# A change to a kernel

A Trainium2 kernel in Tile for eight cores. Each change is traced through the code before it is run; then its result is given, and at the end why.

## The inputs

From the reference program:

~~~python
kernel_name = 'mk_adaln_d1_jaxref_r4_faec64'
~~~

The reference program's inputs, by name, type and shape, before any split over the cores:

~~~text
L0_attn_x: bfloat16 [4, 1024, 1024]
L0_attn_wq_w: bfloat16 [1024, 1024]
L0_attn_wq_b: bfloat16 [1024]
L0_attn_wk_w: bfloat16 [1024, 256]
L0_attn_wk_b: bfloat16 [256]
L0_attn_wv_w: bfloat16 [1024, 256]
L0_attn_wv_b: bfloat16 [256]
L0_attn_wo_w: bfloat16 [1024, 1024]
L0_attn_wo_b: bfloat16 [1024]
L0_ffn_router_w: bfloat16 [4, 1024]
L0_ffn_A: bfloat16 [4, 16, 1024]
L0_ffn_B: bfloat16 [4, 1024, 16]
L0_c: bfloat16 [4, 1024]
L0_wmod: bfloat16 [1024, 6144]
~~~

## The kernel

This version passes the check below.

~~~python
import contextlib
import math
import numpy as np
import concourse.bass as bass
import concourse.tile as tile
from concourse import mybir
from concourse.libnrt import PhysicalAddress, get_dma_mask_from_physical, logical_to_physical_core_id
F32 = mybir.dt.float32
F16 = mybir.dt.float16
BF16 = mybir.dt.bfloat16
ALU = mybir.AluOpType
AF = mybir.ActivationFunctionType
AX = mybir.AxisListType
PSUM = bass.MemoryType.PSUM
EXP_SHIFT = -72.0
CHUNKS = [(0, 256), (256, 128), (384, 128)]
ENGINES_SAME, ENGINES_CROSS = 16, 8
SYNC_DEP = mybir.DependencyInfo(mybir.DependencyClass.Sync, mybir.DependencyReason.DATA)
def input_shard_spec():
    return {"L0_attn_x": (("core_a", "core_b"), "hbm", None)}
def _peer(arm, rank):
    phys = logical_to_physical_core_id(arm.logical - arm.logical % 8 + rank, arm.node_id_4)
    me = int(arm) % 128
    pa = PhysicalAddress.from_phys(phys, node_id=arm.node_id_4)
    mask = get_dma_mask_from_physical(me, phys)
    return {"pid": pa.pnc, "routing_id": pa.rid, "dma_engine_mask": mask}, bin(mask).count("1")
class Jobs:
    def __init__(self):
        self.queue, self.now, self.credit = [], 0, 0.0
    def add(self, name, gen, behind=None):
        self.queue.append([name, gen, 0, behind])
    def ready(self, job):
        return job[2] <= self.now and not any(j[0] == job[3] for j in self.queue)
    def advance(self, job):
        try:
            size, wait, held = next(job[1])
        except StopIteration:
            self.queue.remove(job)
            return 0.0, False
        job[2] = self.now + wait
        if held:
            self.queue.remove(job)
            self.queue.insert(0, job)
            job[2] = self.now
        self.held = held
        return size, held
    held = False
    def spend(self, credit):
        self.now += 1
        self.credit = min(self.credit, 0.0) + credit
        while self.credit > 0:
            job = next((j for j in self.queue if self.ready(j)), None)
            if job is None:
                return
            size, held = self.advance(job)
            self.credit -= size
            if size and not held:
                self.credit = min(self.credit, 0.0)
    def finish(self, name):
        while any(j[0] == name for j in self.queue):
            job = self.queue[0] if self.held else next(j for j in self.queue if j[0] == name)
            self.advance(job)
    def drain(self):
        while self.queue:
            self.now += 1
            for job in list(self.queue):
                if job in self.queue and self.ready(job):
                    while self.advance(job)[1]:
                        pass
def kernel(tc, ins, outs):
    nc = tc.nc
    x, wmod, cin = ins["L0_attn_x"], ins["L0_wmod"], ins["L0_c"]
    wq, wk, wv, wo = (ins["L0_attn_w%s_w" % k] for k in "qkvo")
    bq, bk, bv, bo = (ins["L0_attn_w%s_b" % k] for k in "qkvo")
    router, A, B = ins["L0_ffn_router_w"], ins["L0_ffn_A"], ins["L0_ffn_B"]
    out = outs[0][:, :, :].rearrange("b s d -> (b s) d")
    groups = [list(range(8))]
    pool_only = [mybir.EngineType.Pool]
    in_order = {mybir.EngineType.PE, mybir.EngineType.Activation, mybir.EngineType.DVE}
    pid = nc.partition_id()
    batch = pid // 2
    def after(inst, *earlier):
        for e in earlier:
            tc.add_manual_dep(inst.ins, e.ins.name, SYNC_DEP, reason="keeps the DMA queues free for the exchange")
    with (
        tc.sbuf_pool(name="cst", bufs=1) as cst,
        tc.sbuf_pool(name="wrk", bufs=3) as wrk,
        tc.sbuf_pool(name="ppool", bufs=10) as ppool,
        tc.tile_pool(name="psS", bufs=3, space=PSUM) as psS,
        tc.tile_pool(name="psO", bufs=1, space=PSUM) as psO,
        tc.tile_pool(name="psM", bufs=1, space=PSUM) as psM,
        tc.tile_pool(name="dram", bufs=1, space=bass.MemoryType.DRAM) as dram,
        contextlib.ExitStack() as stack,
    ):
        nc.scalar.preload_act_table_set("natural_log_exp_and_others")
        csb = cst.tile([32, 128], BF16, name="csb")
        nc.sync.dma_start(csb[:], cin[:, :].rearrange("b (c p) -> (b c) p", p=128))
        ident_d = nc.inline_tensor(np.eye(128, dtype=np.float32))
        identf = cst.tile([128, 128], F32, name="identf")
        nc.scalar.dma_start(identf[:], ident_d[:])
        xs = cst.tile([128, 4, 1024], BF16, name="xs")
        xrows = x[0].rearrange("(t p) d -> p t d", p=128)
        wmA = cst.tile([128, 8, 256], BF16, name="wmA")
        wmB = cst.tile([128, 8, 512], BF16, name="wmB")
        wmv = wmod[:, :].rearrange("(c p) n -> p c n", p=128)
        for t in range(2):
            nc.sync.dma_start(xs[:, t], xrows[:, t])
        nc.sync.dma_start(wmA[:], wmv[:, :, bass.ds(pid * 256, 256)])
        for t in range(2, 4):
            nc.sync.dma_start(xs[:, t], xrows[:, t])
        wks = cst.tile([128, 8, 256], BF16, name="wks")
        nc.sync.dma_start(wks[:], wk[:, :].rearrange("(c p) n -> p c n", p=128))
        brow = cst.tile([10, 128], BF16, name="brow")
        for i in range(2):
            nc.gpsimd.dma_start(
                brow[4 * i : 4 * i + 4, :].rearrange("g (j d) -> g j d", j=4),
                bq[512 * i : 512 * i + 512].rearrange("(j f d) -> f j d", j=4, f=4),
            )
        nc.gpsimd.dma_start(brow[8:10, :], bk[:].rearrange("(g p) -> g p", p=128))
        bvb = cst.tile([128, 256], BF16, name="bvb")
        nc.gpsimd.dma_start(bvb[:], bv[:].unsqueeze(0).to_broadcast([128, 256]))
        mallA = cst.tile([128, 8, 8], F32, name="mallA")
        mallB = cst.tile([128, 8, 16], F32, name="mallB")
        KT = [cst.tile([128, 2, 512], F16, name="KT%d" % k) for k in range(2)]
        V = [[cst.tile([128, 4, 4, 33], F16, name="V%d%d" % (k, i)) for i in range(2)] for k in range(2)]
        land = dram.tile([3, 8, 128, 1024], BF16, name="land")
        last = cst.tile([128, 2, 8, 512], BF16, name="last")
        cc = stack.enter_context(tc.collective(
            replica_groups=groups, sems=11,
            shared_outs=[mallA[:], mallB[:], KT[1][:], V[1][0][:], V[1][1][:], land[:], last[:]],
        ))
        s_mod, s_k, s_v, s_y = cc.sems[0:2], cc.sems[2:4], cc.sems[4:6], cc.sems[6:11]
        stack.enter_context(tc.manual_schedule(engines=in_order))
        epsv = cst.tile([128, 1], F32, name="epsv")
        nc.vector.memset(epsv[:], 1e-5)
        sil = cst.tile([32, 128], F32, name="sil")
        nc.vector.tensor_scalar(sil[:], csb[:], -80.0, -1.0, ALU.max, ALU.mult)
        nc.scalar.activation(sil[:], sil[:], AF.Exp)
        nc.scalar.activation(sil[:], sil[:], AF.Ln, bias=1.0)
        nc.scalar.activation(sil[:], sil[:], AF.Exp, scale=-1.0)
        ident = cst.tile([128, 128], F16, name="ident")
        nc.vector.tensor_copy(ident[:], identf[:])
        identb = cst.tile([128, 128], BF16, name="identb")
        nc.vector.tensor_copy(identb[:], identf[:])
        silh = cst.tile([32, 128], F16, name="silh")
        nc.vector.tensor_mul(silh[:], sil[:], csb[:])
        tp = psM.tile([128, 32], F16, tag="m", name="tp")
        nc.tensor.transpose(tp[:], silh[:], ident[0:32, 0:32])
        silT = cst.tile([128, 4, 8], F16, name="silT")
        modA = cst.tile([128, 16], F32, name="modA")
        modB = cst.tile([128, 32], F32, name="modB")
        def modulation(wm, nb, mall, sem, mod):
            mps = psM.tile([128, nb, 4], F32, tag="m", name="mps")
            for c in range(8):
                for j in range(nb):
                    nc.tensor.matmul(
                        mps[:, j, :], wm[:, c, j * 128 : (j + 1) * 128], silT[:, :, c],
                        start=(c == 0 and j == 0), stop=(c == 7 and j == nb - 1),
                    )
            yield
            mloc = cst.tile([128, nb * 4], F32, name="mloc%d" % nb)
            evacs["mod%d" % nb] = nc.vector.tensor_copy(mloc[:], mps[:].rearrange("p j b -> p (j b)"))
            inc = cc.remote_dma_broadcast_einops(mall[:], mloc[:], remote_sem=sem, repeat="R p f -> S p R f")
            cc.wait_inc(sem, inc, acquire=[mall[:]])
            yield
            nc.vector.tensor_copy(
                mod[:], mall[:].rearrange("p r (j b) -> p (r j) b", b=4)[:, :, bass.ds(batch, 1)].rearrange("p n b -> p (n b)")
            )
            yield
        evacs = {}
        sa, ca = modA[:, 0:8], modA[:, 8:16]
        ga, sb, cb, gb = (modB[:, 8 * v : 8 * v + 8] for v in range(4))
        first_mod = modulation(wmA, 2, mallA, s_mod[0], modA)
        hT = [cst.tile([128, 512], F16, name="hT%d" % c) for c in range(8)]
        xh = cst.tile([128, 4, 1024], F16, name="xh", tag="xh_osb")
        tps = [psS.tile([128, 4, 512], F16, tag="s", name="tps%d" % k) for k in range(2)]
        warm = psO.tile([128, 512], F32, tag="o", name="warm")
        stats = [cst.tile([128, 12], F32, name="st%d" % t) for t in range(4)]
        mvs = [cst.tile([128, 4], F32, name="mv%d" % t) for t in range(4)]
        def ln_stats(t):
            nc.vector.bn_stats(stats[t][:, 0:6], xs[:, t, 0:512])
            nc.vector.bn_stats(stats[t][:, 6:12], xs[:, t, 512:1024])
            nc.vector.bn_aggr(mvs[t][:, 0:2], stats[t][:])
            nc.scalar.activation(mvs[t][:, 2:3], mvs[t][:, 1:2], AF.Ln, bias=epsv[:])
            nc.scalar.activation(mvs[t][:, 2:3], mvs[t][:, 2:3], AF.Exp, scale=-0.5)
        def ln_apply(t, on_act):
            mean, rstd, nmr = mvs[t][:, 0:1], mvs[t][:, 2:3], mvs[t][:, 3:4]
            if on_act:
                nc.vector.scalar_tensor_tensor(nmr, mean, -1.0, rstd, ALU.mult, ALU.mult)
                nc.scalar.activation(xh[:, t], xs[:, t], AF.Identity, bias=nmr, scale=rstd)
            else:
                nc.vector.tensor_scalar(xh[:, t], xs[:, t], mean, rstd, ALU.subtract, ALU.mult)
        def turn(t):
            for c in range(8):
                nc.tensor.transpose(tps[c // 4][:, c % 4, t * 128 : (t + 1) * 128], xh[:, t, c * 128 : (c + 1) * 128], ident[:])
        def warm_up(t, n):
            for k in range(n):
                nc.tensor.matmul(warm[:], identb[:], xs[:, t, 0:512], start=True, stop=True)
        bps = psM.tile([128, 10], BF16, tag="m", name="bps")
        bcol = cst.tile([128, 10], F32, name="bcol")
        ln_stats(0)
        nc.vector.tensor_copy(silT[:].rearrange("p b c -> p (b c)"), tp[:])
        warm_up(0, 5)
        ln_stats(1)
        ln_apply(0, True)
        next(first_mod)
        next(first_mod)
        ln_apply(1, True)
        turn(0)
        ln_stats(2)
        turn(1)
        ln_apply(2, True)
        ln_stats(3)
        warm_up(1, 1)
        nc.tensor.transpose(bps[:], brow[:], identb[0:10, 0:10])
        nc.vector.tensor_copy(bcol[:], bps[:])
        next(first_mod)
        nc.vector.tensor_scalar_add(ca, ca, 1.0)
        ln_apply(3, False)
        turn(2)
        warm_up(2, 1)
        turn(3)
        for c in (0, 2, 1, 3, 4, 6, 5, 7):
            src = tps[c // 4][:, c % 4]
            if c % 4 < 2:
                nc.vector.tensor_scalar(hT[c][:], src, ca[:, c : c + 1], sa[:, c : c + 1], ALU.mult, ALU.add)
            else:
                nc.scalar.activation(hT[c][:], src, AF.Identity, bias=sa[:, c : c + 1], scale=ca[:, c : c + 1])
        wqs = cst.tile([128, 8, 1024], BF16, name="wqs")
        wqv = wq[:, :].rearrange("(c p) n -> p c n", p=128)
        wvs = cst.tile([128, 8, 256], BF16, name="wvs")
        after(nc.sync.dma_start(wqs[:, :, 0:512], wqv[:, :, 0:512]), evacs["mod2"])
        after(nc.sync.dma_start(wvs[:], wv[:, :].rearrange("(c p) n -> p c n", p=128)), evacs["mod2"])
        for i in range(2):
            nc.gpsimd.memset(V[0][i][:, :, :, 32:33], 1.0)
        QT = cst.tile([128, 8, 512], F16, name="QT")
        wqg = wqs[:].rearrange("p c (i j f d) -> p c i f j d", i=2, j=4, f=4)
        def send_pair(dst, src, sem):
            for arm in tc.SwitchCoreId(pool_only):
                to, n = _peer(arm, (arm.logical % 8) ^ 1)
                assert n == ENGINES_SAME
                cc.remote_dma(dst, src, remote_sem=sem, **to)
            cc.wait_inc(sem, ENGINES_SAME, acquire=[dst])
        def k_proj(i, pool, tag, split=(3,)):
            ps = pool.tile([128, 512], F32, tag=tag, name="kps")
            for n, c in enumerate((0, 2, 1, 3, 4, 6, 5, 7)):
                nc.tensor.matmul(ps[:], wks[:, c, i * 128 : (i + 1) * 128], hT[c][:], start=(n == 0), stop=(n == 7))
                if n in split:
                    yield 4.0, 0, True
            for h in range(2):
                evacs["k%d" % i] = nc.vector.tensor_scalar_add(
                    KT[0][:, i, 256 * h : 256 * h + 256], ps[:, 256 * h : 256 * h + 256], bcol[:, 8 + i : 9 + i]
                )
            send_pair(KT[1][:, i], KT[0][:, i], s_k[i])
            yield 4.0, 0, False
        ordered = {}
        def q_order(g):
            wqp = wrk.tile([128, 8, 128], BF16, name="wqp", tag="wqp", bufs=2)
            nc.vector.tensor_copy(wqp[:].rearrange("p c (j d) -> p c j d", d=32), wqg[:, :, g // 4, g % 4])
            return wqp
        def q_proj(g, pool, tag, split=(3,)):
            wqp = ordered.pop(g) if g in ordered else q_order(g)
            ps = pool.tile([128, 512], F32, tag=tag, name="qps")
            for c in range(8):
                nc.tensor.matmul(ps[:], wqp[:, c], hT[c][:], start=(c == 0), stop=(c == 7))
                if c in split:
                    yield 3.0, 0, True
            for h in range(2):
                nc.vector.tensor_scalar_add(QT[:, g, 256 * h : 256 * h + 256], ps[:, 256 * h : 256 * h + 256], bcol[:, g : g + 1])
            if g < 7:
                ordered[g + 1] = q_order(g + 1)
            yield 2.0, 0, False
        def v_proj(i, pool, tag):
            ps = pool.tile([128, 4, 4, 32], F32, tag=tag, name="vps")
            for t in range(4):
                for c in range(8):
                    nc.tensor.matmul(
                        ps[:, t].rearrange("p j d -> p (j d)"), hT[c][:, t * 128 : (t + 1) * 128], wvs[:, c, i * 128 : (i + 1) * 128],
                        start=(c == 0), stop=(c == 7),
                    )
                if t == 1:
                    yield 4.0, 0, True
            evacs["v%d" % i] = nc.vector.tensor_add(
                V[0][i][:, :, :, 0:32], ps[:],
                bvb[:, i * 128 : (i + 1) * 128].rearrange("p (j d) -> p j d", d=32).unsqueeze(1).to_broadcast([128, 4, 4, 32]),
            )
            send_pair(V[1][i][:], V[0][i][:], s_v[i])
            yield 4.0, 0, False
        for gen in (k_proj(0, psS, "s"), q_proj(0, psM, "m")):
            for _ in gen:
                pass
        wos = cst.tile([128, 8, 1024], BF16, name="wos")
        arows = cst.tile([68, 1024], BF16, name="arows")
        bsb = cst.tile([128, 8, 4, 16], BF16, name="bsb")
        bob = cst.tile([128, 1024], BF16, name="bob")
        def middle_loads():
            after(nc.sync.dma_start(wqs[:, :, 512:1024], wqv[:, :, 512:1024]), evacs["v0"])
            after(nc.sync.dma_start(wmB[:], wmv[:, :, bass.ds(2048 + pid * 512, 512)]), evacs["v0"])
            yield 0.0, 0, False
        def late_loads():
            first = nc.sync.dma_start(bob[:], bo[:].unsqueeze(0).to_broadcast([128, 1024]))
            after(first, evacs["v1"])
            wov = wo[:, :].rearrange("(cc j f d) n -> j d cc f n", cc=2, j=4, f=4)
            for j in range(4):
                for i in range(2):
                    after(nc.sync.dma_start(wos[32 * j : 32 * j + 32, 4 * i : 4 * i + 4], wov[j, :, i]), evacs["v1"])
            after(nc.sync.dma_start(arows[0:64, :], A[:, :, :].rearrange("e r d -> (e r) d")), evacs["v1"])
            after(nc.sync.dma_start(arows[64:68, :], router[:, :]), evacs["v1"])
            for e in range(4):
                after(nc.sync.dma_start(bsb[:, :, e], B[e].rearrange("(c p) r -> p c r", p=128)), evacs["v1"])
            yield 0.0, 0, False
        wog = wos[:].bitcast(F16)
        gabc = cst.tile([128, 1024], F16, name="gabc")
        gw = cst.tile([128, 1024], F32, name="gw")
        ART = cst.tile([128, 8, 68], F16, name="ART")
        ARM = cst.tile([128, 8, 68], F16, name="ARM")
        abias = cst.tile([128, 68], F32, name="abias")
        bg = cst.tile([128, 8, 64], F16, name="bg")
        BG = cst.tile([64, 1024], F16, name="BG")
        gah = cst.tile([128, 8], F16, name="gah")
        sbh = cst.tile([128, 8], F16, name="sbh")
        sgn = cst.tile([128, 8], F32, name="sgn")
        def second_modulation():
            mod = modulation(wmB, 4, mallB, s_mod[1], modB)
            next(mod)
            next(mod)
            yield 2.0, 4, False
            next(mod)
            nc.gpsimd.tensor_scalar_add(cb, cb, 1.0)
            for g_ in (ga, gb):
                nc.gpsimd.tensor_scalar(sgn[:], g_, 0.0, 2.0, ALU.is_ge, ALU.mult)
                nc.gpsimd.tensor_scalar_add(sgn[:], sgn[:], -1.0)
                nc.gpsimd.tensor_mul(g_, g_, sgn[:])
                nc.gpsimd.tensor_scalar_max(g_, g_, 0.25)
                nc.gpsimd.tensor_mul(g_, g_, sgn[:])
            nc.gpsimd.tensor_copy(gah[:], ga)
            nc.gpsimd.tensor_copy(sbh[:], sb)
            yield 0.0, 1, False
        def gates():
            for hf in range(2):
                ps = psM.tile([128, 512], F32, tag="m", name="gps")
                for k in range(4):
                    c = hf * 4 + k
                    nc.tensor.matmul(ps[:, k * 128 : (k + 1) * 128], gah[:, c : c + 1].to_broadcast([128, 128]), ident[:], start=True, stop=True)
                nc.vector.tensor_copy(gabc[:, hf * 512 : (hf + 1) * 512], ps[:])
                yield 1.0, 1, False
            nc.gpsimd.tensor_mul(gw[:], bob[:], gabc[:])
            for c in range(8):
                nc.vector.tensor_mul(wog[:, c], wos[:, c], gabc[:])
                yield 0.5, 1, False
        def ffn_weights():
            for hf in range(2):
                ps = psM.tile([128, 4, 68], BF16, tag="m", name="aps")
                for k in range(4):
                    c = hf * 4 + k
                    nc.tensor.transpose(ps[:, k], arows[:, c * 128 : (c + 1) * 128], identb[0:68, 0:68])
                nc.vector.tensor_copy(ART[:, hf * 4 : hf * 4 + 4], ps[:])
                for k in range(4):
                    c = hf * 4 + k
                    nc.vector.tensor_scalar_mul(ARM[:, c], ART[:, c], cb[:, c : c + 1])
                yield 1.0, 1, False
            ps = psM.tile([128, 68], F32, tag="m", name="abps")
            for c in range(8):
                nc.tensor.matmul(ps[:], sbh[:, c : c + 1].to_broadcast([128, 128]), ART[:, c], start=(c == 0), stop=(c == 7))
            nc.vector.tensor_copy(abias[:], ps[:])
            yield 1.0, 1, False
            for c in range(8):
                nc.vector.tensor_scalar(bg[:, c], bsb[:, c].rearrange("p e r -> p (e r)"), gb[:, c : c + 1], 4.0, ALU.mult, ALU.mult)
            yield 1.0, 1, False
            ps = psM.tile([64, 8, 128], F16, tag="m", name="bgps")
            for c in range(8):
                nc.tensor.transpose(ps[:, c], bg[:, c], ident[:])
            nc.vector.tensor_copy(BG[:], ps[:].rearrange("p c q -> p (c q)"))
            yield 2.0, 1, False
        scale = 1.0 / math.sqrt(32.0)
        osb = cst.tile([128, 4, 1024], F16, name="osb", tag="xh_osb")
        ptiles, otile = {}, {}
        def scores(ch, g, kg):
            q0, nq = CHUNKS[ch]
            kpu = 512 // nq
            sp = [psS.tile([128, 2, kpu, nq], F32, tag="s", name="sp%d" % hp) for hp in range(2)]
            for kk in range(kpu):
                for j in range(4):
                    kt = kg * kpu + kk
                    nc.tensor.matmul(
                        sp[j // 2][:, j % 2, kk, :],
                        KT[kt // 4][32 * j : 32 * j + 32, g // 4, kt % 4 * 128 : (kt % 4 + 1) * 128],
                        QT[32 * j : 32 * j + 32, g, q0 : q0 + nq],
                        start=True, stop=True,
                    )
            for hp in range(2):
                pt = ppool.tile([128, 2, kpu, nq], BF16, tag="p", name="pt")
                nc.scalar.activation(pt[:], sp[hp][:], AF.Exp, bias=EXP_SHIFT, scale=scale)
                ptiles[ch, g, kg, hp] = pt
        def pv(ch, g, kg):
            q0, nq = CHUNKS[ch]
            nqt, kpu = nq // 128, 512 // nq
            last_kg = 8 // kpu - 1
            if kg == 0:
                otile[0] = psO.tile([128, nqt, 4, 33], F32, tag="o", name="ot")
            ot = otile[0]
            for hp in range(2):
                pt = ptiles.pop((ch, g, kg, hp))
                for kk in range(kpu):
                    kt = kg * kpu + kk
                    for j2 in range(2):
                        j = hp * 2 + j2
                        for t in range(nqt):
                            nc.tensor.matmul(
                                ot[:, t, j, :], pt[:, j2, kk, t * 128 : (t + 1) * 128], V[kt // 4][g // 4][:, kt % 4, j, :],
                                start=(kg == 0 and hp == 0 and kk == 0 and j2 == 0 and t == 0),
                                stop=(kg == last_kg and hp == 1 and kk == kpu - 1 and j2 == 1 and t == nqt - 1),
                            )
            if kg == last_kg:
                rl = wrk.tile([128, nqt, 4, 1], F32, name="rl", tag="rl")
                nc.vector.reciprocal(rl[:], ot[:, :, :, 32:33])
                t0 = q0 // 128
                nc.vector.tensor_mul(
                    osb[:, t0 : t0 + nqt, g * 128 : (g + 1) * 128].rearrange("p t (j d) -> p t j d", d=32),
                    ot[:, :, :, 0:32], rl[:].to_broadcast([128, nqt, 4, 32]),
                )
                if g == 7:
                    for t in range(t0, t0 + nqt):
                        jobs.add("tail%d" % t, tail(t), "tail%d" % (t - 3))
        ysb = cst.tile([128, 4, 1024], BF16, name="ysb")
        def tail(t):
            final = t == 3
            pool, tag = (psS, "s") if final else (psM, "m")
            ps = pool.tile([128, 8, 128], F16, tag=tag, name="otp")
            oT = wrk.tile([128, 8, 128], F16, name="oT", tag="oT")
            for c in range(8):
                nc.tensor.transpose(ps[:, c], osb[:, t, c * 128 : (c + 1) * 128], ident[:])
            if final:
                nc.scalar.copy(oT[:, 0:4], ps[:, 0:4])
                nc.vector.tensor_copy(oT[:, 4:8], ps[:, 4:8])
            else:
                nc.vector.tensor_copy(oT[:], ps[:])
            yield 2.0, 1, False
            xb = wrk.tile([128, 1024], F32, name="xb", tag="xb", bufs=2)
            nc.gpsimd.tensor_add(xb[:], xs[:, t], gw[:])
            x1 = wrk.tile([128, 1024], F32, name="x1", tag="x1")
            st = wrk.tile([128, 2, 6], F32, name="st2", tag="st2")
            for nh in range(2):
                cols = slice(nh * 512, (nh + 1) * 512)
                ps = pool.tile([128, 512], F32, tag=tag, name="wops")
                for c in range(8):
                    nc.tensor.matmul(ps[:], oT[:, c], wog[:, c, cols], start=(c == 0), stop=(c == 7))
                    if c in (2, 5):
                        yield 3.0, 0, True
                nc.vector.tensor_add(x1[:, cols], ps[:], xb[:, cols])
                nc.vector.bn_stats(st[:, nh], x1[:, cols])
                if nh == 0:
                    yield 2.0, 1, False
            mv = wrk.tile([128, 2], F32, name="mv2", tag="mv2")
            nc.vector.bn_aggr(mv[:], st[:].rearrange("p a b -> p (a b)"))
            yield 2.0, 1, False
            rstd = wrk.tile([128, 1], F32, name="rstd2", tag="rstd2")
            nc.scalar.activation(rstd[:], mv[:, 1:2], AF.Ln, bias=epsv[:])
            nc.scalar.activation(rstd[:], rstd[:], AF.Exp, scale=-0.5)
            yield 0.0, 1, False
            xh2 = wrk.tile([128, 1024], F16, name="xh2", tag="xh2")
            for nh in range(2):
                cols = slice(nh * 512, (nh + 1) * 512)
                nc.vector.tensor_scalar(xh2[:, cols], x1[:, cols], mv[:, 0:1], rstd[:], ALU.subtract, ALU.mult)
            yield 0.0, 1, False
            ps = pool.tile([128, 8, 128], F16, tag=tag, name="htp")
            hT2 = wrk.tile([128, 8, 128], F16, name="hT2", tag="hT2")
            for c in range(8):
                nc.tensor.transpose(ps[:, c], xh2[:, c * 128 : (c + 1) * 128], ident[:])
            if final:
                nc.scalar.copy(hT2[:, 0:4], ps[:, 0:4])
                nc.vector.tensor_copy(hT2[:, 4:8], ps[:, 4:8])
            else:
                nc.vector.tensor_copy(hT2[:], ps[:])
            yield 2.0, 1, False
            ps = pool.tile([128, 68], F32, tag=tag, name="mips")
            for c in range(8):
                nc.tensor.matmul(ps[:], hT2[:, c], ARM[:, c], start=(c == 0), stop=(c == 7))
            ml = wrk.tile([128, 72], F32, name="ml", tag="ml")
            nc.vector.memset(ml[:, 68:72], -3.0e38)
            nc.vector.tensor_add(ml[:, 0:68], ps[:], abias[:])
            top = wrk.tile([128, 8], F32, name="top", tag="top")
            nc.vector.max(top[:], ml[:, 64:72])
            nm = wrk.tile([128, 1], F32, name="nm", tag="nm")
            nc.vector.tensor_scalar_mul(nm[:], top[:, 0:1], -1.0)
            yield 2.0, 1, False
            ex = wrk.tile([128, 4], F32, name="ex", tag="ex")
            nc.scalar.activation(ex[:], ml[:, 64:68], AF.Exp, bias=nm[:])
            yield 0.0, 1, False
            gt = wrk.tile([128, 4, 1], F32, name="gt", tag="gt")
            gs = wrk.tile([128, 1], F32, name="gs", tag="gs")
            nc.vector.scalar_tensor_tensor(
                gt[:].rearrange("p e o -> p (e o)"), ml[:, 64:68], top[:, 1:2], ex[:], ALU.is_ge, ALU.mult, accum_out=gs[:]
            )
            nc.vector.reciprocal(gs[:], gs[:])
            mg = wrk.tile([128, 4, 16], F16, name="mg", tag="mg")
            nc.vector.scalar_tensor_tensor(
                mg[:], ml[:, 0:64].rearrange("p (e r) -> p e r", r=16), gs[:], gt[:].to_broadcast([128, 4, 16]), ALU.mult, ALU.mult
            )
            yield 0.0, 1, False
            ps = pool.tile([64, 128], F16, tag=tag, name="mgps")
            nc.tensor.transpose(ps[:], mg[:].rearrange("p e r -> p (e r)"), ident[:])
            mgT = wrk.tile([64, 128], F16, name="mgT", tag="mgT")
            nc.vector.tensor_copy(mgT[:], ps[:])
            yield 1.0, 1, False
            for nh in range(2):
                cols = slice(nh * 512, (nh + 1) * 512)
                ps = pool.tile([128, 512], F32, tag=tag, name="dps")
                nc.tensor.matmul(ps[:], mgT[:], BG[:, cols], start=True, stop=True)
                nc.vector.tensor_add(ysb[:, t, cols], ps[:], x1[:, cols])
                if final:
                    send(t, nh)
                yield 1.0, 1, False
            if not final:
                send(t, None)
        ov = out.rearrange("(r t p) d -> t p r d", t=4, p=128)
        def send(t, nh):
            cols = slice(0, 1024) if nh is None else slice(nh * 512, (nh + 1) * 512)
            sem = s_y[t + (nh or 0)]
            whole = land[t] if nh is None else last[:, nh]
            for arm in tc.SwitchCoreId(pool_only):
                rank = arm.logical % 8
                if rank == 0:
                    cc.wait_inc(sem, 3 * ENGINES_SAME + 4 * ENGINES_CROSS, acquire=[whole])
                else:
                    to, n = _peer(arm, 0)
                    assert n == (ENGINES_SAME if rank < 4 else ENGINES_CROSS)
                    dst = land[t, rank] if nh is None else last[:, nh, rank]
                    cc.remote_dma(dst, ysb[:, t, cols], remote_sem=sem, **to)
            with tc.If(pid == 0):
                nc.sync.dma_start(ov[t, :, 0, cols], ysb[:, t, cols])
                if nh is None:
                    nc.sync.dma_start(ov[t, :, 1:8], land[t, 1:8].rearrange("r p d -> p r d"))
                else:
                    nc.sync.dma_start(ov[t, :, 1:4, cols], last[:, nh, 1:4])
                    nc.scalar.dma_start(ov[t, :, 4:8, cols], last[:, nh, 4:8])
        late_split = (2, 5)
        jobs = Jobs()
        jobs.add("q1", q_proj(1, psM, "m"))
        jobs.add("v0", v_proj(0, psM, "m"))
        jobs.add("middle", middle_loads())
        for g in (2, 3):
            jobs.add("q%d" % g, q_proj(g, psM, "m"))
        jobs.add("k1", k_proj(1, psM, "m"))
        jobs.add("v1", v_proj(1, psM, "m"))
        jobs.add("late", late_loads())
        jobs.add("q4", q_proj(4, psM, "m"))
        jobs.add("mod", second_modulation())
        jobs.add("gates", gates(), "mod")
        for g in (5, 6, 7):
            jobs.add("q%d" % g, q_proj(g, psM, "m", late_split))
        jobs.add("ffn", ffn_weights(), "mod")
        steps = []
        for ch, (q0, nq) in enumerate(CHUNKS):
            steps += [(ch, g, kg) for g in range(8) for kg in range(8 * nq // 512)]
        half = 4 * CHUNKS[0][1] // 512
        own = [(0, g, kg) for g in range(2) for kg in range(half)]
        peer = [(0, g, kg) for g in range(2) for kg in range(half, 2 * half)]
        order = own + peer + steps[4 * half :]
        credits = {}
        done = set()
        for n, step in enumerate(order):
            if step[0] == 0:
                jobs.finish("q%d" % step[1])
                if step[1] >= 4:
                    jobs.finish("v1")
            scores(*step)
            jobs.spend(3.0)
            if n >= 3:
                jobs.finish("v0")
                for _ in range(2):
                    if steps and steps[0] in done:
                        pv(*steps.pop(0))
            done.add(step)
        while steps:
            pv(*steps.pop(0))
        jobs.drain()
~~~

## The check

Each version is built for the chip and then run in the instruction-level simulator with its race detector on. The run must end, and the outputs must be finite and agree with the reference within bounds. A version can fail by a data race, a semaphore race, a deadlock, NaN or inf, wrong values, a read of memory that it has not written, or a refusal by the build. The simulator fills memory that was never written with NaN and refuses most reads of bytes that still belong to an earlier tile. Tile gives a tile its slot at its first write; tiles of one tag take their slots in the order in which the code first writes them, while other ready work may be reordered; a deadlock over slots is found when the kernel is built.

## Change 1, to the kernel above

~~~diff
--- before.py
+++ after.py
@@ -24,49 +24,56 @@
     pa = PhysicalAddress.from_phys(phys, node_id=arm.node_id_4)
     mask = get_dma_mask_from_physical(me, phys)
     return {"pid": pa.pnc, "routing_id": pa.rid, "dma_engine_mask": mask}, bin(mask).count("1")
+LARGE, SMALL, NONE = range(3)
 class Jobs:
     def __init__(self):
-        self.queue, self.now, self.credit = [], 0, 0.0
-    def add(self, name, gen, behind=None):
-        self.queue.append([name, gen, 0, behind])
-    def ready(self, job):
-        return job[2] <= self.now and not any(j[0] == job[3] for j in self.queue)
+        self.queue, self.now, self.held = [], 0, None
+    def add(self, name, gen, behind=None, kind=LARGE):
+        self.queue.append([name, gen, 0, kind, behind])
+    def ready(self, kind):
+        return next((j for j in self.queue if j[3] == kind and self.may_run(j)), None)
+    def may_run(self, job):
+        return job[2] <= self.now and not any(k[0] == job[4] for k in self.queue)
     def advance(self, job):
         try:
-            size, wait, held = next(job[1])
+            size, wait, held, job[3] = next(job[1])
         except StopIteration:
+            size, wait, held = 0.0, 0, False
             self.queue.remove(job)
-            return 0.0, False
         job[2] = self.now + wait
         if held:
-            self.queue.remove(job)
-            self.queue.insert(0, job)
-            job[2] = self.now
-        self.held = held
-        return size, held
-    held = False
-    def spend(self, credit):
+            self.held = job
+        elif self.held is job:
+            self.held = None
+        return size
+    def first_slot(self, credit):
         self.now += 1
-        self.credit = min(self.credit, 0.0) + credit
-        while self.credit > 0:
-            job = next((j for j in self.queue if self.ready(j)), None)
+        while credit > 0:
+            job = self.held or self.ready(LARGE) or self.ready(SMALL)
             if job is None:
                 return
-            size, held = self.advance(job)
-            self.credit -= size
-            if size and not held:
-                self.credit = min(self.credit, 0.0)
+            credit -= self.advance(job)
+            if self.held is None and job[3] != NONE:
+                return
+    def second_slot(self):
+        if self.held is None and (job := self.ready(SMALL)):
+            self.advance(job)
+        seen = []
+        while job := next((j for j in self.queue if j[3] == NONE and j not in seen), None):
+            seen.append(job)
+            while job in self.queue and job[3] == NONE and self.may_run(job):
+                self.advance(job)
     def finish(self, name):
         while any(j[0] == name for j in self.queue):
-            job = self.queue[0] if self.held else next(j for j in self.queue if j[0] == name)
-            self.advance(job)
+            self.advance(self.held or next(j for j in self.queue if j[0] == name))
     def drain(self):
         while self.queue:
             self.now += 1
             for job in list(self.queue):
-                if job in self.queue and self.ready(job):
-                    while self.advance(job)[1]:
-                        pass
+                if job in self.queue and self.may_run(job):
+                    self.advance(job)
+                    while self.held:
+                        self.advance(job)
 def kernel(tc, ins, outs):
     nc = tc.nc
     x, wmod, cin = ins["L0_attn_x"], ins["L0_wmod"], ins["L0_c"]
@@ -86,12 +93,13 @@
         tc.sbuf_pool(name="cst", bufs=1) as cst,
         tc.sbuf_pool(name="wrk", bufs=3) as wrk,
         tc.sbuf_pool(name="ppool", bufs=10) as ppool,
-        tc.tile_pool(name="psS", bufs=3, space=PSUM) as psS,
         tc.tile_pool(name="psO", bufs=1, space=PSUM) as psO,
         tc.tile_pool(name="psM", bufs=1, space=PSUM) as psM,
         tc.tile_pool(name="dram", bufs=1, space=bass.MemoryType.DRAM) as dram,
         contextlib.ExitStack() as stack,
     ):
+        early_cm = tc.tile_pool(name="psE", bufs=6, space=PSUM)
+        psE = early_cm.__enter__()
         nc.scalar.preload_act_table_set("natural_log_exp_and_others")
         csb = cst.tile([32, 128], BF16, name="csb")
         nc.sync.dma_start(csb[:], cin[:, :].rearrange("b (c p) -> (b c) p", p=128))
@@ -173,7 +181,7 @@
         first_mod = modulation(wmA, 2, mallA, s_mod[0], modA)
         hT = [cst.tile([128, 512], F16, name="hT%d" % c) for c in range(8)]
         xh = cst.tile([128, 4, 1024], F16, name="xh", tag="xh_osb")
-        tps = [psS.tile([128, 4, 512], F16, tag="s", name="tps%d" % k) for k in range(2)]
+        tps = [psE.tile([128, 2, 512], F16, tag="e", name="tps%d" % k) for k in range(4)]
         warm = psO.tile([128, 512], F32, tag="o", name="warm")
         stats = [cst.tile([128, 12], F32, name="st%d" % t) for t in range(4)]
         mvs = [cst.tile([128, 4], F32, name="mv%d" % t) for t in range(4)]
@@ -192,7 +200,7 @@
                 nc.vector.tensor_scalar(xh[:, t], xs[:, t], mean, rstd, ALU.subtract, ALU.mult)
         def turn(t):
             for c in range(8):
-                nc.tensor.transpose(tps[c // 4][:, c % 4, t * 128 : (t + 1) * 128], xh[:, t, c * 128 : (c + 1) * 128], ident[:])
+                nc.tensor.transpose(tps[c // 2][:, c % 2, t * 128 : (t + 1) * 128], xh[:, t, c * 128 : (c + 1) * 128], ident[:])
         def warm_up(t, n):
             for k in range(n):
                 nc.tensor.matmul(warm[:], identb[:], xs[:, t, 0:512], start=True, stop=True)
@@ -209,20 +217,19 @@
         turn(0)
         ln_stats(2)
         turn(1)
-        ln_apply(2, True)
         ln_stats(3)
+        ln_apply(2, False)
         warm_up(1, 1)
         nc.tensor.transpose(bps[:], brow[:], identb[0:10, 0:10])
         nc.vector.tensor_copy(bcol[:], bps[:])
+        turn(2)
         next(first_mod)
         nc.vector.tensor_scalar_add(ca, ca, 1.0)
         ln_apply(3, False)
-        turn(2)
-        warm_up(2, 1)
         turn(3)
         for c in (0, 2, 1, 3, 4, 6, 5, 7):
-            src = tps[c // 4][:, c % 4]
-            if c % 4 < 2:
+            src = tps[c // 2][:, c % 2]
+            if c // 2 % 2 == 0:
                 nc.vector.tensor_scalar(hT[c][:], src, ca[:, c : c + 1], sa[:, c : c + 1], ALU.mult, ALU.add)
             else:
                 nc.scalar.activation(hT[c][:], src, AF.Identity, bias=sa[:, c : c + 1], scale=ca[:, c : c + 1])
@@ -246,13 +253,15 @@
             for n, c in enumerate((0, 2, 1, 3, 4, 6, 5, 7)):
                 nc.tensor.matmul(ps[:], wks[:, c, i * 128 : (i + 1) * 128], hT[c][:], start=(n == 0), stop=(n == 7))
                 if n in split:
-                    yield 4.0, 0, True
+                    yield 4.0, 0, True, LARGE
             for h in range(2):
-                evacs["k%d" % i] = nc.vector.tensor_scalar_add(
-                    KT[0][:, i, 256 * h : 256 * h + 256], ps[:, 256 * h : 256 * h + 256], bcol[:, 8 + i : 9 + i]
-                )
+                dst, src = KT[0][:, i, 256 * h : 256 * h + 256], ps[:, 256 * h : 256 * h + 256]
+                if i == 0:
+                    nc.scalar.activation(dst, src, AF.Identity, bias=bcol[:, 8:9])
+                else:
+                    nc.vector.tensor_scalar_add(dst, src, bcol[:, 9:10])
             send_pair(KT[1][:, i], KT[0][:, i], s_k[i])
-            yield 4.0, 0, False
+            yield 4.0, 0, False, NONE
         ordered = {}
         def q_order(g):
             wqp = wrk.tile([128, 8, 128], BF16, name="wqp", tag="wqp", bufs=2)
@@ -264,12 +273,12 @@
             for c in range(8):
                 nc.tensor.matmul(ps[:], wqp[:, c], hT[c][:], start=(c == 0), stop=(c == 7))
                 if c in split:
-                    yield 3.0, 0, True
+                    yield 3.0, 0, True, LARGE
             for h in range(2):
                 nc.vector.tensor_scalar_add(QT[:, g, 256 * h : 256 * h + 256], ps[:, 256 * h : 256 * h + 256], bcol[:, g : g + 1])
             if g < 7:
                 ordered[g + 1] = q_order(g + 1)
-            yield 2.0, 0, False
+            yield 2.0, 0, False, NONE
         def v_proj(i, pool, tag):
             ps = pool.tile([128, 4, 4, 32], F32, tag=tag, name="vps")
             for t in range(4):
@@ -279,16 +288,19 @@
                         start=(c == 0), stop=(c == 7),
                     )
                 if t == 1:
-                    yield 4.0, 0, True
+                    yield 4.0, 0, True, LARGE
             evacs["v%d" % i] = nc.vector.tensor_add(
                 V[0][i][:, :, :, 0:32], ps[:],
                 bvb[:, i * 128 : (i + 1) * 128].rearrange("p (j d) -> p j d", d=32).unsqueeze(1).to_broadcast([128, 4, 4, 32]),
             )
             send_pair(V[1][i][:], V[0][i][:], s_v[i])
-            yield 4.0, 0, False
-        for gen in (k_proj(0, psS, "s"), q_proj(0, psM, "m")):
+            yield 4.0, 0, False, NONE
+        ordered[0] = q_order(0)
+        for gen in (k_proj(0, psE, "e"), q_proj(0, psE, "e")):
             for _ in gen:
                 pass
+        early_cm.__exit__(None, None, None)
+        psS = stack.enter_context(tc.tile_pool(name="psS", bufs=3, space=PSUM, reuse_waits="tile"))
         wos = cst.tile([128, 8, 1024], BF16, name="wos")
         arows = cst.tile([68, 1024], BF16, name="arows")
         bsb = cst.tile([128, 8, 4, 16], BF16, name="bsb")
@@ -296,7 +308,7 @@
         def middle_loads():
             after(nc.sync.dma_start(wqs[:, :, 512:1024], wqv[:, :, 512:1024]), evacs["v0"])
             after(nc.sync.dma_start(wmB[:], wmv[:, :, bass.ds(2048 + pid * 512, 512)]), evacs["v0"])
-            yield 0.0, 0, False
+            yield 0.0, 0, False, NONE
         def late_loads():
             first = nc.sync.dma_start(bob[:], bo[:].unsqueeze(0).to_broadcast([128, 1024]))
             after(first, evacs["v1"])
@@ -308,7 +320,7 @@
             after(nc.sync.dma_start(arows[64:68, :], router[:, :]), evacs["v1"])
             for e in range(4):
                 after(nc.sync.dma_start(bsb[:, :, e], B[e].rearrange("(c p) r -> p c r", p=128)), evacs["v1"])
-            yield 0.0, 0, False
+            yield 0.0, 0, False, NONE
         wog = wos[:].bitcast(F16)
         gabc = cst.tile([128, 1024], F16, name="gabc")
         gw = cst.tile([128, 1024], F32, name="gw")
@@ -324,7 +336,7 @@
             mod = modulation(wmB, 4, mallB, s_mod[1], modB)
             next(mod)
             next(mod)
-            yield 2.0, 4, False
+            yield 1.0, 4, False, NONE
             next(mod)
             nc.gpsimd.tensor_scalar_add(cb, cb, 1.0)
             for g_ in (ga, gb):
@@ -335,7 +347,7 @@
                 nc.gpsimd.tensor_mul(g_, g_, sgn[:])
             nc.gpsimd.tensor_copy(gah[:], ga)
             nc.gpsimd.tensor_copy(sbh[:], sb)
-            yield 0.0, 1, False
+            yield 0.0, 1, False, NONE
         def gates():
             for hf in range(2):
                 ps = psM.tile([128, 512], F32, tag="m", name="gps")
@@ -343,11 +355,11 @@
                     c = hf * 4 + k
                     nc.tensor.matmul(ps[:, k * 128 : (k + 1) * 128], gah[:, c : c + 1].to_broadcast([128, 128]), ident[:], start=True, stop=True)
                 nc.vector.tensor_copy(gabc[:, hf * 512 : (hf + 1) * 512], ps[:])
-                yield 1.0, 1, False
+                yield 1.0, 1, False, NONE if hf else SMALL
             nc.gpsimd.tensor_mul(gw[:], bob[:], gabc[:])
             for c in range(8):
                 nc.vector.tensor_mul(wog[:, c], wos[:, c], gabc[:])
-                yield 0.5, 1, False
+                yield 0.0, 1, False, NONE
         def ffn_weights():
             for hf in range(2):
                 ps = psM.tile([128, 4, 68], BF16, tag="m", name="aps")
@@ -358,20 +370,20 @@
                 for k in range(4):
                     c = hf * 4 + k
                     nc.vector.tensor_scalar_mul(ARM[:, c], ART[:, c], cb[:, c : c + 1])
-                yield 1.0, 1, False
+                yield 1.0, 1, False, SMALL
             ps = psM.tile([128, 68], F32, tag="m", name="abps")
             for c in range(8):
                 nc.tensor.matmul(ps[:], sbh[:, c : c + 1].to_broadcast([128, 128]), ART[:, c], start=(c == 0), stop=(c == 7))
             nc.vector.tensor_copy(abias[:], ps[:])
-            yield 1.0, 1, False
+            yield 1.0, 1, False, NONE
             for c in range(8):
                 nc.vector.tensor_scalar(bg[:, c], bsb[:, c].rearrange("p e r -> p (e r)"), gb[:, c : c + 1], 4.0, ALU.mult, ALU.mult)
-            yield 1.0, 1, False
+            yield 1.0, 1, False, SMALL
             ps = psM.tile([64, 8, 128], F16, tag="m", name="bgps")
             for c in range(8):
                 nc.tensor.transpose(ps[:, c], bg[:, c], ident[:])
             nc.vector.tensor_copy(BG[:], ps[:].rearrange("p c q -> p (c q)"))
-            yield 2.0, 1, False
+            yield 2.0, 1, False, NONE
         scale = 1.0 / math.sqrt(32.0)
         osb = cst.tile([128, 4, 1024], F16, name="osb", tag="xh_osb")
         ptiles, otile = {}, {}
@@ -435,7 +447,7 @@
                 nc.vector.tensor_copy(oT[:, 4:8], ps[:, 4:8])
             else:
                 nc.vector.tensor_copy(oT[:], ps[:])
-            yield 2.0, 1, False
+            yield 2.0, 1, False, LARGE
             xb = wrk.tile([128, 1024], F32, name="xb", tag="xb", bufs=2)
             nc.gpsimd.tensor_add(xb[:], xs[:, t], gw[:])
             x1 = wrk.tile([128, 1024], F32, name="x1", tag="x1")
@@ -446,23 +458,23 @@
                 for c in range(8):
                     nc.tensor.matmul(ps[:], oT[:, c], wog[:, c, cols], start=(c == 0), stop=(c == 7))
                     if c in (2, 5):
-                        yield 3.0, 0, True
+                        yield 3.0, 0, True, LARGE
                 nc.vector.tensor_add(x1[:, cols], ps[:], xb[:, cols])
                 nc.vector.bn_stats(st[:, nh], x1[:, cols])
                 if nh == 0:
-                    yield 2.0, 1, False
+                    yield 2.0, 1, False, LARGE
             mv = wrk.tile([128, 2], F32, name="mv2", tag="mv2")
             nc.vector.bn_aggr(mv[:], st[:].rearrange("p a b -> p (a b)"))
-            yield 2.0, 1, False
+            yield 2.0, 1, False, NONE
             rstd = wrk.tile([128, 1], F32, name="rstd2", tag="rstd2")
             nc.scalar.activation(rstd[:], mv[:, 1:2], AF.Ln, bias=epsv[:])
             nc.scalar.activation(rstd[:], rstd[:], AF.Exp, scale=-0.5)
-            yield 0.0, 1, False
+            yield 0.0, 1, False, NONE
             xh2 = wrk.tile([128, 1024], F16, name="xh2", tag="xh2")
             for nh in range(2):
                 cols = slice(nh * 512, (nh + 1) * 512)
                 nc.vector.tensor_scalar(xh2[:, cols], x1[:, cols], mv[:, 0:1], rstd[:], ALU.subtract, ALU.mult)
-            yield 0.0, 1, False
+            yield 0.0, 1, False, LARGE
             ps = pool.tile([128, 8, 128], F16, tag=tag, name="htp")
             hT2 = wrk.tile([128, 8, 128], F16, name="hT2", tag="hT2")
             for c in range(8):
@@ -472,7 +484,7 @@
                 nc.vector.tensor_copy(hT2[:, 4:8], ps[:, 4:8])
             else:
                 nc.vector.tensor_copy(hT2[:], ps[:])
-            yield 2.0, 1, False
+            yield 2.0, 1, False, SMALL
             ps = pool.tile([128, 68], F32, tag=tag, name="mips")
             for c in range(8):
                 nc.tensor.matmul(ps[:], hT2[:, c], ARM[:, c], start=(c == 0), stop=(c == 7))
@@ -483,10 +495,10 @@
             nc.vector.max(top[:], ml[:, 64:72])
             nm = wrk.tile([128, 1], F32, name="nm", tag="nm")
             nc.vector.tensor_scalar_mul(nm[:], top[:, 0:1], -1.0)
-            yield 2.0, 1, False
+            yield 2.0, 1, False, NONE
             ex = wrk.tile([128, 4], F32, name="ex", tag="ex")
             nc.scalar.activation(ex[:], ml[:, 64:68], AF.Exp, bias=nm[:])
-            yield 0.0, 1, False
+            yield 0.0, 1, False, NONE
             gt = wrk.tile([128, 4, 1], F32, name="gt", tag="gt")
             gs = wrk.tile([128, 1], F32, name="gs", tag="gs")
             nc.vector.scalar_tensor_tensor(
@@ -497,12 +509,12 @@
             nc.vector.scalar_tensor_tensor(
                 mg[:], ml[:, 0:64].rearrange("p (e r) -> p e r", r=16), gs[:], gt[:].to_broadcast([128, 4, 16]), ALU.mult, ALU.mult
             )
-            yield 0.0, 1, False
+            yield 0.0, 1, False, SMALL
             ps = pool.tile([64, 128], F16, tag=tag, name="mgps")
             nc.tensor.transpose(ps[:], mg[:].rearrange("p e r -> p (e r)"), ident[:])
             mgT = wrk.tile([64, 128], F16, name="mgT", tag="mgT")
             nc.vector.tensor_copy(mgT[:], ps[:])
-            yield 1.0, 1, False
+            yield 1.0, 1, False, SMALL
             for nh in range(2):
                 cols = slice(nh * 512, (nh + 1) * 512)
                 ps = pool.tile([128, 512], F32, tag=tag, name="dps")
@@ -510,7 +522,7 @@
                 nc.vector.tensor_add(ysb[:, t, cols], ps[:], x1[:, cols])
                 if final:
                     send(t, nh)
-                yield 1.0, 1, False
+                yield 1.0, 1, False, NONE if nh else SMALL
             if not final:
                 send(t, None)
         ov = out.rearrange("(r t p) d -> t p r d", t=4, p=128)
@@ -538,18 +550,18 @@
         jobs = Jobs()
         jobs.add("q1", q_proj(1, psM, "m"))
         jobs.add("v0", v_proj(0, psM, "m"))
-        jobs.add("middle", middle_loads())
+        jobs.add("middle", middle_loads(), "v0", NONE)
         for g in (2, 3):
             jobs.add("q%d" % g, q_proj(g, psM, "m"))
         jobs.add("k1", k_proj(1, psM, "m"))
         jobs.add("v1", v_proj(1, psM, "m"))
-        jobs.add("late", late_loads())
+        jobs.add("late", late_loads(), "v1", NONE)
         jobs.add("q4", q_proj(4, psM, "m"))
-        jobs.add("mod", second_modulation())
-        jobs.add("gates", gates(), "mod")
+        jobs.add("mod", second_modulation(), "q4", SMALL)
+        jobs.add("gates", gates(), "mod", SMALL)
         for g in (5, 6, 7):
             jobs.add("q%d" % g, q_proj(g, psM, "m", late_split))
-        jobs.add("ffn", ffn_weights(), "mod")
+        jobs.add("ffn", ffn_weights(), "mod", SMALL)
         steps = []
         for ch, (q0, nq) in enumerate(CHUNKS):
             steps += [(ch, g, kg) for g in range(8) for kg in range(8 * nq // 512)]
@@ -557,7 +569,6 @@
         own = [(0, g, kg) for g in range(2) for kg in range(half)]
         peer = [(0, g, kg) for g in range(2) for kg in range(half, 2 * half)]
         order = own + peer + steps[4 * half :]
-        credits = {}
         done = set()
         for n, step in enumerate(order):
             if step[0] == 0:
@@ -565,12 +576,13 @@
                 if step[1] >= 4:
                     jobs.finish("v1")
             scores(*step)
-            jobs.spend(3.0)
+            jobs.first_slot(3.0)
             if n >= 3:
                 jobs.finish("v0")
                 for _ in range(2):
                     if steps and steps[0] in done:
                         pv(*steps.pop(0))
+            jobs.second_slot()
             done.add(step)
         while steps:
             pv(*steps.pop(0))
~~~

### Trace

1. The diff, hunk by hunk.
- `Jobs`: kinds LARGE/SMALL/NONE; `spend` becomes `first_slot` and `second_slot`; the held job is an attribute and no longer moves to the queue front.
- Pools: `psS` opens later; `psE` (6 bufs, tag "e") takes PSUM first.
- `tps`: four `[128, 2, 512]` F16 tiles; `turn` and the `hT` loop index by `c // 2`.
- Prologue: `ln_apply(2, False)` after `ln_stats(3)`; `turn(2)` earlier; one `warm_up` removed.
- `k_proj`: i=0 evacuates on ScalarE and `evacs["k…"]` goes.
- `q_order(0)` is hoisted; k0 and q0 use `psE`; it closes and `psS` opens with `reuse_waits="tile"`.
- Every job yield gains a kind; some costs change.
- Job list: middle behind v0, late behind v1, mod behind q4.
- Main loop: `first_slot` after scores, `second_slot` after pv.

2. PSUM space. `psO` has 1 bank and `psM` 1. A `tps` tile is 2*512*2 = 2048 bytes, one bank, so `psE` holds 6 banks: total 8. `kps` and `qps` are 512 fp32, also one bank. First writes under "e" number 4+1+1 = 6, so no slot is reused. After the exit, `psS` needs 3 slots of 2*512*4 = 4096 bytes, again 6 banks. `psE` is the last PSUM pool opened when it closes. The total stays 8 of 8.

3. Does a score tile overwrite live `psE` data? The first `sp` writes on PE follow q0's matmuls in code order, and PE is under `manual_schedule`. The pending readers are the `hT` reads, the ScalarE evacuation of `kps` and the DVE evacuation of `qps`, all emitted earlier and none waiting on a score. Waiting for them cannot make a cycle. How the builder realises `reuse_waits="tile"` is not printed; per-tile waits on overlapping tiles are what the name requests.

4. `tps` readers. `c // 2 % 2 == 0` gives c = 0,1,4,5 to DVE (tiles 0 and 2) and 2,3,6,7 to ScalarE (tiles 1 and 3). Each bank therefore has one reader engine, and all `turn` calls precede the loop. The Trainium skill's PSUM page says two engines on one bank and quadrant collide; this split avoids that. Transposes fill 128 contiguous F16 columns from even offsets, so the 2-byte pairs are aligned words.

5. Prologue order. `ln_apply(2, False)` on DVE reads `mvs[2][:, 2:3]`, written by ScalarE in `ln_stats(2)`, and `mvs[2][:, 0:1]` from `bn_aggr`. `turn(2)` then waits on DVE's `xh[:, 2]`. DVE's third `next(first_mod)` comes later and depends on the remote broadcast, which the earlier `next` issued. No engine waits on something behind itself. The removed warm-up wrote only `warm`, which nobody reads.

6. k0 on ScalarE: `activation(dst, src, AF.Identity, bias=bcol[:, 8:9])`, fp32 PSUM to F16 SBUF; AF.Identity with a bias column is already used for `hT`. `bcol` is filled earlier from `bps`. Is `evacs["k0"]` read anywhere? Only `mod2`, `v0` and `v1` are. `q_order(0)` reads `wqs` columns 0:512, whose DMA is emitted above it.

7. `psM` has one slot and three engines run in code order, so opening a second "m" tile while a held job is mid-accumulation would deadlock. `second_slot` still runs NONE segments while something is held. Every segment following a NONE yield: generator ends, middle/late DMAs, mod's DVE copy and GpSimd work, the `gw` and `wog` multiplies, the `bg` build, `rstd`, `xh2`, `ex`, `gt`/`mg`, and `send`. None writes `psM`. SMALL runs only if `self.held is None`, and unheld yields come after the evacuation. Closed.

8. Early trips.
- n=0: q1 first half (3.0), held.
- n=1: q1 ends, credit 1, v0 first half, held; `second_slot` removes q1.
- n=2: v0 ends; `second_slot` removes v0, then runs middle.
- n=3,4: q2, then q3 starts. n=5: q3 ends and calls `q_order(4)`, reading `wqs` columns from 512; middle was emitted at n=2. k1 starts.
- n=6: k1 ends. n=7,8: v1, then late in the same `second_slot`.
- n=9,10: q4, then q5 starts. n=12: q5 ends. n=14: q6 ends. n=16: q7 ends.

Scores for g=2 start at n=8 and for g=7 at n=28. K1 is emitted by n=6, before g=4 at n=16.

9. Is mod starved until the tails need it? At n=16 credit 1 remains and no LARGE job is ready, so mod runs with a wait of 4. Its second segment is n=20, removal n=21. n=22: gates hf=0 and ffn hf=0, in turn. n=23: gates hf=1, ffn hf=1. n=24: `abps`, `gw` and `wog` 0. n=25: `bg`. n=26: `BG`. `wog` c comes at n=24+c, so `wog` 7 at n=31.

pv lags one step: (0,7,3), index 31, is popped at n=32 and adds tail0 and tail1. tail0 begins at n=33, its `wog` matmuls at n=34. `late` at n=8 supplies `bob`, `wos`, `arows` and `bsb`. The ordering holds.

10. `drain` has a sharp edge: `while self.held: self.advance(job)` is right only if the held job is `job`. Is anything held on entry? tail0: S1 n=33, nh0 n=34-36, nh1 n=37-39. tail1: S1 n=39, nh0 n=40-42, nh1 n=44-46. tail0's `htp` falls at n=43, `mips` at n=46. tail2 is added at n=48 (index 47); S1 n=50, nh0 n=51-53, nh1 n=54-56. tail0 sends at n=54 and leaves. tail1's `mips` is n=56, its `dps` n=60 and 61, send n=62. tail2: `htp` n=59, `mips` n=60, `mgps` n=63. After n=63 `self.held` is None.

tail3 is added after the loop with tail0 gone. In `drain` its held yields complete inside the inner loop. No stranded hold.

11. tail0's `send` at n=54 falls while tail2 holds `psM`. The `tc.If` contains only DMAs; PE later continues tail2's accumulation in its own bank. No `ot` accumulation is pending there: pv has just finished index 53. Semaphore counts and their `acquire` lists are unaltered, and tails send in the order 0, 1, 2, 3 on every core.

12. Buffers. `wqp` (2): `q_order(g+1)` takes the slot of g-1, whose matmuls are already emitted. `xb` (2): tail2's at n=51 follows tail0's last read at n=39. `x1` (3): tail3 reuses tail0's after n=53. `pt` peaks at 8 of 10. All job yields are four-tuples, matching `size, wait, held, job[3] = next(job[1])`.

13. Forecast. The riskiest access is the first score tile landing on former `psE` banks; every reader of those banks is emitted earlier and reuse waits per tile. The stranded hold in `drain` does not occur on this schedule, and `wog` precedes tail0. No fault was found; the residual risk is the builder's treatment of the new pool. A pass is expected.

Verdict before the run: it passes the check (chance of passing: 87 in 100).

### Result

The version passed the check.

## Why change 1 passed

A near version deadlocked:

~~~text
concourse.bass_interp.DeadlockException: Deadlock detected!
Tile xb_6298 (needed by I-6299, InstTensorTensor from kernel.py::450) is waiting for a slot of tag 'xb' (without tag= or offset=, a tile's tag is its name) of pool 'wrk' (bufs=2); all of that tag's slots are held by xb_4077, xb_5157.
Tile htp_4174 (needed by I-4176, InstMatmult from kernel.py::479) is waiting for a slot of tag 'm' of pool 'psM' (bufs=1); all of that tag's slots are held by wops_4081.
If the tiles on a line above must be live at the same time, raise bufs= for their tag or give some of them another tag.
[cut]
~~~

From that version to this one:

~~~diff
--- before.py
+++ after.py
@@ -39,9 +39,11 @@
             size, wait, held, job[3] = next(job[1])
         except StopIteration:
+            size, wait, held = 0.0, 0, False
             self.queue.remove(job)
+        job[2] = self.now + wait
+        if held:
+            self.held = job
+        elif self.held is job:
             self.held = None
-            return 0.0
-        job[2] = self.now + wait
-        self.held = job if held else None
         return size
     def first_slot(self, credit):
~~~

`psM` has `bufs=1`, so a job that yields with `held` True leaves its "m" tile mid-accumulation, and no other job may open one. `second_slot` nevertheless advances NONE segments of other jobs during a hold. What keeps this right is `elif self.held is job:`: only the holder's own unheld yield or end clears the hold.

The near version had `self.held = job if held else None`, so any job's unheld yield cleared it. Recounted, tail1 holds its first `wops` at n=40 and 41 while `second_slot` runs tail0's `rstd` and `xh2`. The latter yields LARGE and clears the hold. At n=42 `self.held or self.ready(LARGE)` would then pick tail0, earlier in the queue, and open `htp`. PE, in code order, waits there for a slot that frees only after tail1's later matmuls. The message matches: `htp_4174` waits for 'm', held by `wops_4081`. Likely these are tail0's and tail1's; the `xb` wait would follow from tail1 never reading its `xb`. In the passing version n=42 finishes tail1's half and tail0's `htp` comes at n=43.

The rule, one live slot with PE in order, comes from the code and the message. The deadlock was found in the build, so nothing reached a chip.

The trace in hindsight. The forecast was right. Step 7 decided it: it named the one-slot `psM` deadlock and checked that no segment after a NONE yield writes `psM`. It did not quote `elif self.held is job:`, the line that lets a hold survive those segments; step 10's timetable relies on it. Step 13 ranked the `psE` to `psS` handover as riskiest, while the near run shows the hold was the closer edge.

Trips, peaks and slot counts recount as stated. 

Step 3 rested partly on the name `reuse_waits="tile"`, whose working is not printed; the pass settles that doubt for the simulator only.

To carry over. When a job scheduler over a one-slot PSUM tag lets other jobs advance during a hold, check that only the holder's own advance can clear the hold, and follow a trip where an earlier-queued job becomes ready meanwhile.
